# A change to a kernel

A Trainium2 kernel in Tile for eight cores. Each change is traced through the code before it is run; then its result is given, and at the end why.

## The inputs

From the reference program:

~~~python
kernel_name = 'mk_flamingo_gated_d1_seqx_r8_808dc8'
~~~

The reference program's inputs, by name, type and shape, before any split over the cores:

~~~text
x: bfloat16 [2, 512, 128]
ctx_1024: bfloat16 [2, 32, 128]
g_xattn: bfloat16 [1]
g_ffn: bfloat16 [1]
L0_xattn_Wq: bfloat16 [128, 128]
L0_xattn_bq: bfloat16 [128]
L0_xattn_Wk: bfloat16 [128, 128]
L0_xattn_bk: bfloat16 [128]
L0_xattn_Wv: bfloat16 [128, 128]
L0_xattn_bv: bfloat16 [128]
L0_xattn_Wo: bfloat16 [128, 128]
L0_ffn_Wg: bfloat16 [8, 128]
L0_ffn_W1: bfloat16 [8, 128, 512]
L0_ffn_b1: bfloat16 [8, 512]
L0_ffn_W2: bfloat16 [8, 512, 128]
L0_ffn_b2: bfloat16 [8, 128]
~~~

## The kernel

This version passes the check below.

~~~python
import numpy as np
import ml_dtypes
from concourse import mybir
import concourse.bass as bass
BF = mybir.dt.bfloat16
F32 = mybir.dt.float32
U32 = mybir.dt.uint32
ACT = mybir.ActivationFunctionType
ALU = mybir.AluOpType
AX = mybir.AxisListType
ENG = mybir.EngineType
def input_shard_spec():
    return {
        "x": (("core_a",), ("core_b", "hbm"), None),
        "ctx_1024": (("core_a",), None, None),
    }
def kernel(tc, ins, outs):
    with tc.sbuf_pool(name="sb", bufs=1) as sb, tc.psum_pool(name="ps", bufs=1) as ps:
        body(tc, ins, outs, sb, ps)
def body(tc, ins, outs, sb, ps):
    nc = tc.nc
    out = outs[0]
    x, ctx = ins["x"], ins["ctx_1024"]
    Wq, Wk, Wv, Wo = (ins["L0_xattn_" + n] for n in ("Wq", "Wk", "Wv", "Wo"))
    bq, bk, bv = (ins["L0_xattn_" + n] for n in ("bq", "bk", "bv"))
    Wg, W1, b1, W2, b2 = (ins["L0_ffn_" + n] for n in ("Wg", "W1", "b1", "W2", "b2"))
    V, A, P, T, SY = nc.vector, nc.scalar, nc.gpsimd, nc.tensor, nc.sync
    every = [sb.tile([128, 512], BF, name="every%d" % h) for h in range(2)]
    with tc.manual_schedule(engines={ENG.PE, ENG.Activation, ENG.DVE, ENG.Pool, ENG.SP}):
        def S(shape, dt, name):
            return sb.tile(shape, dt, name=name)
        def bank(n, dt, name):
            return ps.tile([128, 512 if dt == F32 else 1024], dt, name=name, offset=2048 * n)
        def mm(o, l, r, start, stop):
            return T.matmul(o, l, r, start=start, stop=stop, skip_group_check=True)
        x_sb = S([128, 128], BF, "x_sb")
        ctx_sb = S([128, 128], BF, "ctx_sb")
        wk_sb, wq_sb, wv_sb, wo_sb = (S([128, 128], BF, n) for n in ("wk_sb", "wq_sb", "wv_sb", "wo_sb"))
        bkc, bqc, bvc = (S([128, 1], BF, n) for n in ("bkc", "bqc", "bvc"))
        gc = S([128, 2], BF, "gc")
        BR = S([128, 512], BF, "BR")
        wg_sb = S([128, 128], BF, "wg_sb")
        b2s = S([128, 128], BF, "b2s")
        w1_sb = S([128, 8, 512], BF, "w1_sb")
        w2_sb = S([128, 8, 4, 128], BF, "w2_sb")
        dummy = S([128, 512], BF, "dummy")
        ident = S([128, 128], BF, "ident")
        perm = S([128, 2, 16, 4], BF, "perm")
        mask16 = S([128, 16], BF, "mask16")
        em = S([128, 4, 16], BF, "em")
        Gx = S([128, 128], BF, "Gx")
        eps, one = S([128, 1], F32, "eps"), S([128, 1], F32, "one")
        A.preload_act_table_set("natural_log_exp_and_others")
        V.memset(dummy[:], 0.0)
        V.memset(ident[:], 0.0)
        V.memset(perm[:], 0.0)
        V.memset(mask16[:], 1.0)
        V.memset(em[:], 1.0)
        V.memset(eps[:], 1e-5)
        V.memset(one[:], 1.0)
        V.memset(ctx_sb[32:64, :], 0.0)
        V.memset(ctx_sb[64:128, :], 0.0)
        V.memset(BR[:], 0.0)
        V.memset(wg_sb[:], 0.0)
        V.memset(b2s[:], 0.0)
        V.memset(Gx[:], 0.0)
        SY.dma_start(out=x_sb[:], in_=x[0])
        SY.dma_start(out=wk_sb[:], in_=Wk[:, :])
        SY.dma_start(out=ctx_sb[0:32, :], in_=ctx[0])
        SY.dma_start(out=wq_sb[:], in_=Wq[:, :])
        SY.dma_start(out=bkc[:], in_=bk[:].unsqueeze(1))
        SY.dma_start(out=bqc[:], in_=bq[:].unsqueeze(1))
        SY.dma_start(out=wv_sb[:], in_=Wv[:, :])
        SY.dma_start(out=gc[:, 0:1], in_=ins["g_xattn"][:].unsqueeze(0).to_broadcast([128, 1]))
        SY.dma_start(out=gc[:, 1:2], in_=ins["g_ffn"][:].unsqueeze(0).to_broadcast([128, 1]))
        SY.dma_start(out=wo_sb[:], in_=Wo[:, :])
        SY.dma_start(out=wg_sb[0:8, :], in_=Wg[:, :])
        SY.dma_start(out=BR[0:8, :], in_=b1[:, :])
        SY.dma_start(out=bvc[:], in_=bv[:].unsqueeze(1))
        for e in range(0, 8, 2):
            SY.dma_start(out=w1_sb[:, e:e + 2, :], in_=W1[e:e + 2].rearrange("e h i -> h e i"))
        SY.dma_start(out=b2s[0:8, :], in_=b2[:, :])
        for e in range(0, 8, 2):
            SY.dma_start(out=w2_sb[:, e:e + 2], in_=W2[e:e + 2].rearrange("e (p c) h -> p e c h", c=4))
        P.affine_select(out=ident[:], in_=ident[:], compare_op=ALU.not_equal, fill=1.0, base=0,
                        pattern=[[-1, 128]], channel_multiplier=1)
        P.affine_select(out=perm[:], in_=perm[:], compare_op=ALU.not_equal, fill=1.0, base=0,
                        pattern=[[-4, 2], [-8, 16], [-1, 4]], channel_multiplier=1)
        permf = perm[:].rearrange("p h a b -> p (h a b)")
        P.affine_select(out=mask16[:], in_=mask16[:], compare_op=ALU.is_ge, fill=0.0, base=0,
                        pattern=[[-8, 16]], channel_multiplier=1)
        P.affine_select(out=mask16[:], in_=mask16[:], compare_op=ALU.is_ge, fill=0.0, base=7,
                        pattern=[[8, 16]], channel_multiplier=-1)
        kmask = S([128, 16, 32], BF, "kmask")
        P.tensor_copy(kmask[:], mask16[:].unsqueeze(2).to_broadcast([128, 16, 32]))
        P.affine_select(out=em[:], in_=em[:], compare_op=ALU.is_ge, fill=0.0, base=0,
                        pattern=[[128, 4], [-32, 16]], channel_multiplier=1)
        P.affine_select(out=em[:], in_=em[:], compare_op=ALU.is_ge, fill=0.0, base=31,
                        pattern=[[-128, 4], [32, 16]], channel_multiplier=-1)
        ef = S([128, 4, 16, 8], BF, "ef")
        for j in range(4):
            P.tensor_copy(ef[:, j], em[:, j].unsqueeze(2).to_broadcast([128, 16, 8]))
        tgx, tgf = S([128, 1], F32, "tgx"), S([128, 1], F32, "tgf")
        P.tensor_scalar(tgx[:], gc[:, 0:1], 30.0, None, op0=ALU.min)
        P.tensor_scalar(tgf[:], gc[:, 1:2], 30.0, None, op0=ALU.min)
        cent = S([128, 128], BF, "cent")
        V.tensor_scalar(cent[:], ident[:], -1.0 / 128, None, op0=ALU.add)
        iota = S([128, 8], F32, "iota")
        P.iota(iota[:], pattern=[[1, 8]], base=0, channel_multiplier=0, allow_small_or_imprecise_dtypes=True)
        wb = bank(7, F32, "wb")
        def warm(k, n=512):
            for _ in range(k):
                mm(wb[:, 0:n], dummy[:, 0:128], dummy[:, 0:n], True, True)
        def sel(r, n):
            return ident[:, r:r + 1].to_broadcast([128, n])
        b1v = BR[:].rearrange("e (p c) -> e p c", c=4)
        hp = {}
        hbank = (5, 6, 7, 2, 3, 0, 4, 1)
        def prefill(e, cs=(0, 1, 2, 3)):
            first = e not in hp
            if first:
                hp[e] = bank(hbank[e], F32, "hp%d" % e)
            for c in cs:
                mm(hp[e][:, 128 * c:128 * c + 128], b1v[:, :, c], sel(e, 128), first and c == cs[0], False)
        warm(4)
        warm(2, 128)
        st1 = S([128, 6], F32, "st1")
        V.bn_stats(st1[:], x_sb[:])
        mv1 = S([128, 2], F32, "mv1")
        V.bn_aggr(mv1[:], st1[:])
        ln1 = S([128, 1], F32, "ln1")
        r1 = S([128, 1], BF, "r1")
        xc = S([128, 128], BF, "xc")
        V.tensor_scalar(xc[:], x_sb[:], mv1[:, 0:1], None, op0=ALU.subtract)
        t0 = bank(0, BF, "t0")
        T.transpose(t0[:, 0:128], wk_sb[:], ident[:])
        warm(1, 128)
        t1 = bank(3, BF, "t1")
        T.transpose(t1[:, 0:128], ctx_sb[:], ident[:])
        wkT = S([128, 128], BF, "wkT")
        A.activation(ln1[:], mv1[:, 1:2], ACT.Ln, bias=eps[:])
        A.copy(wkT[:], t0[:, 0:128])
        A.activation(r1[:], ln1[:], ACT.Exp, scale=-0.5)
        t3 = bank(1, F32, "t3")
        mm(t3[:, 0:128], xc[:], permf, True, True)
        warm(2, 128)
        t2 = bank(2, BF, "t2")
        T.transpose(t2[:, 0:128], wq_sb[:], ident[:])
        ctxT = S([128, 4, 32], BF, "ctxT")
        V.tensor_copy(ctxT[:], t1[:, 0:32].unsqueeze(1).to_broadcast([128, 4, 32]))
        wqT = S([128, 128], BF, "wqT")
        V.tensor_copy(wqT[:], t2[:, 0:128])
        xcT = S([128, 128], BF, "xcT")
        A.copy(xcT[:], t3[:, 0:128])
        kt = bank(0, F32, "kt")
        mm(kt[:, 0:32], wkT[:], ctxT[:, 0], True, True)
        rb = bank(4, F32, "rb")
        mm(rb[:, 0:128], r1[:].to_broadcast([128, 128]), permf, True, True)
        warm(3, 128)
        ktb = S([128, 32], BF, "ktb")
        A.activation(ktb[:], kt[:, 0:32], ACT.Identity, bias=bkc[:])
        rbs = S([128, 128], F32, "rbs")
        A.copy(rbs[:], rb[:, 0:128])
        q0 = bank(1, F32, "q0")
        mm(q0[:, 0:128], wqT[:], xcT[:], True, True)
        warm(3, 128)
        KB = S([128, 16, 32], BF, "KB")
        KBf = KB[:].rearrange("p h m -> p (h m)")
        def mask_k(i):
            V.tensor_tensor(KB[:, 8 * i:8 * i + 8], ktb[:].unsqueeze(1).to_broadcast([128, 8, 32]),
                            kmask[:, 8 * i:8 * i + 8], op=ALU.mult)
        mask_k(0)
        qT = S([128, 128], BF, "qT")
        V.tensor_tensor(qT[:], q0[:, 0:128], rbs[:], op=ALU.mult)
        mask_k(1)
        sA, sB = bank(2, F32, "sA"), bank(3, F32, "sB")
        sTA, sTB = bank(0, F32, "sTA"), bank(4, F32, "sTB")
        bqb = bqc[:].to_broadcast([128, 128])
        nm = S([128, 16], BF, "nm")
        pT = S([128, 512], BF, "pT")
        v4 = bank(6, F32, "v4")
        v4b = S([128, 128], BF, "v4b")
        A.activation(tgx[:], tgx[:], ACT.Exp, scale=2.0)
        for i, s in enumerate((sA, sB)):
            mm(s[:, 0:256], bqb, KBf[:, 256 * i:256 * i + 256], True, False)
            mm(s[:, 0:256], qT[:], KBf[:, 256 * i:256 * i + 256], False, True)
            if i == 0:
                t5 = bank(5, BF, "t5")
                T.transpose(t5[:, 0:128], wv_sb[:], ident[:])
                wvT = S([128, 128], BF, "wvT")
                A.copy(wvT[:], t5[:, 0:128])
            V.tensor_reduce(nm[:, 8 * i:8 * i + 8], s[:, 0:256].rearrange("p (h m) -> p h m", h=8), AX.X, ALU.max,
                            negate=True)
        for i, s in enumerate((sTA, sTB)):
            for j in range(2):
                k = 256 * i + 128 * j
                mm(s[:, 128 * j:128 * j + 128], KBf[:, k:k + 128], bqb, j == 0, False)
                mm(s[:, 128 * j:128 * j + 128], KBf[:, k:k + 128], qT[:], False, False)
                if i == 1 and j == 0:
                    mm(v4[:, 0:128], ctxT[:].rearrange("p j m -> p (j m)"), wvT[:], True, True)
        A.activation(tgx[:], tgx[:], ACT.Ln, bias=one[:])
        A.activation(tgx[:], tgx[:], ACT.Exp, scale=-1.0)
        A.copy(v4b[:], v4[:, 0:128])
        VB = S([128, 4, 128], BF, "VB")
        V.tensor_tensor(VB[:], v4b[:].unsqueeze(1).to_broadcast([128, 4, 128]),
                        ef[:].rearrange("p j h d -> p j (h d)"), op=ALU.mult)
        P.tensor_scalar(tgx[:], tgx[:], -2.0, 1.0, op0=ALU.mult, op1=ALU.add)
        for i, s in enumerate((sTA, sTB)):
            for h in range(8):
                p = 32 * (h % 4)
                T.matmul(s[p:p + 32, 128 * (h // 4):128 * (h // 4) + 128],
                         nm[:, 8 * i + h:8 * i + h + 1].to_broadcast([128, 32]), ident[:], start=False, stop=True,
                         tile_position=(0, p), skip_group_check=True)
            A.activation(pT[:, 256 * i:256 * i + 256], s[:, 0:256], ACT.Exp, scale=8 ** -0.5)
        xw = bank(5, F32, "xw")
        xtp, wgp, wop = xw[:, 384:512], xw[:, 0:64].bitcast(BF), xw[:, 128:384]
        T.transpose(wgp, wg_sb[:], ident[:])
        mm(xtp, x_sb[:], permf, True, False)
        mm(wop[:, 0:128], wo_sb[:], cent[:], False, False)
        mm(wop[:, 128:256], wo_sb[:], ident[:], False, False)
        wgT = S([128, 8], BF, "wgT")
        V.tensor_copy(wgT[:], wgp[:, 0:8])
        xT = S([128, 128], BF, "xT")
        prefill(2)
        x2c, x2r = bank(0, F32, "x2c"), bank(1, F32, "x2r")
        V.memset(x2c[:, 128:129], (128 * 1e-5) ** 0.5)
        A.activation(tgf[:], tgf[:], ACT.Exp, scale=2.0)
        smp, otp = bank(2, F32, "smp"), bank(3, F32, "otp")
        cw, b1c = S([128, 8], BF, "cw"), S([128, 8], F32, "b1c")
        for j in range(4):
            mm(smp[:, 0:128], ef[:, j].rearrange("p h d -> p (h d)"), pT[:, 128 * j:128 * j + 128], j == 0, j == 3)
        mm(v4[:, 256:264], cent[:], wgT[:], False, True)
        mm(v4[:, 272:280], b1v[:, :, 0], ident[:, 0:8], False, True)
        for j in range(4):
            mm(otp[:, 0:128], VB[:, j], pT[:, 128 * j:128 * j + 128], j == 0, j == 3)
        woT = S([128, 264], BF, "woT")
        V.tensor_scalar(woT[:, 0:256], wop[:, 0:256], tgx[:], None, op0=ALU.mult)
        V.tensor_copy(xT[:], xtp)
        V.tensor_copy(cw[:], v4[:, 256:264])
        lsm = S([128, 128], F32, "lsm")
        A.activation(lsm[:], smp[:, 0:128], ACT.Ln)
        rsm = S([128, 128], F32, "rsm")
        A.activation(rsm[:], lsm[:], ACT.Exp, scale=-1.0)
        A.activation(tgf[:], tgf[:], ACT.Ln, bias=one[:])
        A.activation(tgf[:], tgf[:], ACT.Exp, scale=-1.0)
        P.tensor_scalar(tgf[:], tgf[:], -2.0, 1.0, op0=ALU.mult, op1=ALU.add)
        hg = S([128, 1], F32, "hg")
        P.tensor_scalar(hg[:], tgf[:], 0.5, None, op0=ALU.mult)
        prefill(6)
        mm(v4[:, 264:272], wo_sb[:], cw[:], False, True)
        V.tensor_scalar(woT[:, 256:264], v4[:, 264:272], tgx[:], None, op0=ALU.mult)
        bvb = bvc[:].to_broadcast([128, 128])
        x2t = x2r[:, 256:384]
        mm(x2c[:, 0:128], xT[:], cent[:], True, False)
        mm(x2r[:, 0:128], xT[:], ident[:], True, False)
        mm(x2r[:, 128:136], xT[:], cw[:], False, False)
        mm(x2t, cent[:], xT[:], False, False)
        mm(x2c[:, 0:128], bvb, woT[:, 0:128], False, False)
        mm(x2t, woT[:, 0:128], bvb, False, False)
        prefill(3, (0, 1))
        mm(x2r[:, 0:136], bvb, woT[:, 128:264], False, False)
        oT = S([128, 128], BF, "oT")
        V.tensor_tensor(oT[:], otp[:, 0:128], rsm[:], op=ALU.mult)
        V.tensor_copy(b1c[:], v4[:, 272:280])
        mm(x2c[:, 0:128], oT[:], woT[:, 0:128], False, True)
        mm(x2r[:, 0:136], oT[:], woT[:, 128:264], False, False)
        mm(x2t, woT[:, 0:128], oT[:], False, True)
        prefill(3, (2, 3))
        sq = S([128, 129], F32, "sq")
        ss = S([128, 1], F32, "ss")
        A.activation(sq[:], x2c[:, 0:129], ACT.Square, accum_out=ss[:])
        lg = S([128, 8], F32, "lg")
        V.tensor_copy(lg[:], x2r[:, 128:136])
        x2ts = S([128, 128], F32, "x2ts")
        V.tensor_copy(x2ts[:], x2t)
        top = S([128, 8], F32, "top")
        V.max(top[:], lg[:])
        x2s = S([128, 128], F32, "x2s")
        V.tensor_copy(x2s[:], x2r[:, 0:128])
        ln2 = S([128, 1], F32, "ln2")
        r2 = S([128, 1], BF, "r2")
        A.activation(ln2[:], ss[:], ACT.Ln, scale=1.0 / 128)
        A.activation(r2[:], ln2[:], ACT.Exp, scale=-0.5)
        A.preload_act_table_set("gelu_and_others")
        prefill(0)
        prefill(5, (1, 2, 3))
        rb2 = hp[5][:, 0:128]
        mm(rb2, r2[:].to_broadcast([128, 128]), ident[:], False, True)
        prefill(1)
        prefill(4)
        idx = S([128, 8], U32, "idx")
        V.max_index(idx[:], top[:], lg[:])
        dl, dr = S([128, 1], F32, "dl"), S([128, 1], F32, "dr")
        V.tensor_scalar(dl[:], top[:, 0:1], top[:, 1:2], -0.5, op0=ALU.subtract, op1=ALU.mult)
        idf = S([128, 2], F32, "idf")
        V.tensor_copy(idf[:], idx[:, 0:2])
        xmT = S([128, 128], BF, "xmT")
        V.tensor_tensor(xmT[:], rb2, x2ts[:], op=ALU.mult)
        V.tensor_tensor(dr[:], dl[:], r2[:], op=ALU.mult)
        m1, md, ms, G0, G = (S([128, 8], F32, n) for n in ("m1", "md", "ms", "G0", "G"))
        V.tensor_scalar(m1[:], iota[:], idf[:, 0:1], None, op0=ALU.is_equal)
        V.scalar_tensor_tensor(md[:], iota[:], idf[:, 1:2], m1[:], op0=ALU.is_equal, op1=ALU.subtract)
        V.scalar_tensor_tensor(ms[:], iota[:], idf[:, 1:2], m1[:], op0=ALU.is_equal, op1=ALU.add)
        th = S([128, 1], F32, "th")
        A.activation(th[:], dr[:], ACT.Tanh)
        V.scalar_tensor_tensor(G0[:], md[:], th[:], ms[:], op0=ALU.mult, op1=ALU.add)
        V.tensor_scalar(G[:], G0[:], hg[:], None, op0=ALU.mult)
        V.tensor_scalar(Gx[:, 0:8], G0[:], hg[:], None, op0=ALU.mult)
        hT = {}
        def up(e):
            w1v = w1_sb[:, e, :].rearrange("k (p c) -> k p c", c=4)
            for c in range(4):
                mm(hp[e][:, 128 * c:128 * c + 128], w1v[:, :, c], xmT[:], False, c == 3)
            hT[e] = S([128, 512], BF, "hT%d" % e)
            A.activation(hT[e][:], hp[e][:], ACT.Gelu)
        acc = {}
        mine = S([128, 128], BF, "mine")
        ob = {}
        def exp(e):
            ob[e] = bank(hbank[e if e < 7 else 0], F32, "o%d" % e)
            for c in range(4):
                mm(ob[e][:, 0:128], hT[e][:, 128 * c:128 * c + 128], w2_sb[:, e, c], c == 0, c == 3)
        def gate(e, k):
            na = S([128, 128], F32, "acc%d" % e)
            V.scalar_tensor_tensor(na[:], ob[e][:, 0:128], G[:, e:e + 1], acc[k][:], op0=ALU.mult, op1=ALU.add)
            acc[k] = na
        V.tensor_copy(rb2, b1c[:, 5:6].to_broadcast([128, 128]))
        GT, b2c = S([128, 128], BF, "GT"), S([128, 128], F32, "b2c")
        acc["a"], acc["b"] = x2s, b2c
        up(0)
        up(1)
        prefill(7)
        up(2)
        up(3)
        exp(0)
        up(4)
        ob[1] = bank(hbank[1], F32, "o1")
        gtp = ob[1][:, 448:512].bitcast(BF)
        T.transpose(gtp, Gx[:], ident[:])
        gate(0, "a")
        for c in range(4):
            mm(ob[1][:, 0:128], hT[1][:, 128 * c:128 * c + 128], w2_sb[:, 1, c], c == 0, c == 3)
        V.tensor_copy(GT[:], gtp)
        gate(1, "a")
        up(5)
        exp(2)
        gate(2, "a")
        b2p = ob[0][:, 128:256]
        mm(b2p, GT[:], b2s[:], False, True)
        V.tensor_copy(b2c[:], b2p)
        up(6)
        exp(3)
        gate(3, "a")
        up(7)
        for e, k in ((4, "a"), (5, "b"), (6, "a"), (7, "b")):
            exp(e)
            gate(e, k)
        V.tensor_tensor(mine[:], acc["a"][:], acc["b"][:], op=ALU.add)
    with tc.collective(replica_groups=[list(range(8))], shared_outs=[e[:] for e in every], sems=2) as cc:
        for h in range(2):
            n = cc.remote_dma_broadcast_einops(every[h][:], mine[64 * h:64 * h + 64, :], remote_sem=cc.sems[h],
                                               repeat="R (a b) f -> S (R a) (b f)", sizes={"b": 4})
        for h in range(2):
            cc.wait_inc(cc.sems[h], n, acquire=[every[h][:]])
    of = out[:, :, :].flatten().rearrange("(p h f) -> h p f", p=128, h=2)
    nc.sync.dma_start(out=of[0], in_=every[0][:])
    nc.scalar.dma_start(out=of[1], in_=every[1][:])
~~~

## The check

Each version is built for the chip and then run in the instruction-level simulator with its race detector on. The run must end, and the outputs must be finite and agree with the reference within bounds. A version can fail by a data race, a semaphore race, a deadlock, NaN or inf, wrong values, a read of memory that it has not written, or a refusal by the build. The simulator fills memory that was never written with NaN and refuses most reads of bytes that still belong to an earlier tile. Tile gives a tile its slot at its first write; tiles of one tag take their slots in the order in which the code first writes them, while other ready work may be reordered; a deadlock over slots is found when the kernel is built.

## Change 1, to the kernel above

~~~diff
--- before.py
+++ after.py
@@ -29,8 +29,9 @@
     with tc.manual_schedule(engines={ENG.PE, ENG.Activation, ENG.DVE, ENG.Pool, ENG.SP}):
         def S(shape, dt, name):
             return sb.tile(shape, dt, name=name)
+        allb = ps.tile([128, 8, 512], F32, name="allb")
         def bank(n, dt, name):
-            return ps.tile([128, 512 if dt == F32 else 1024], dt, name=name, offset=2048 * n)
+            return allb[:, n] if dt == F32 else allb[:, n].bitcast(dt)
         def mm(o, l, r, start, stop):
             return T.matmul(o, l, r, start=start, stop=stop, skip_group_check=True)
         x_sb = S([128, 128], BF, "x_sb")
@@ -114,14 +115,14 @@
         def sel(r, n):
             return ident[:, r:r + 1].to_broadcast([128, n])
         b1v = BR[:].rearrange("e (p c) -> e p c", c=4)
-        hp = {}
-        hbank = (5, 6, 7, 2, 3, 0, 4, 1)
+        hbank = (4, 7, 0, 3, 6, 2, 5, 1)
+        groups = ((0, 1), (2, 3, 4), (5, 6), (7,))
+        hp = {e: allb[:, b] for e, b in enumerate(hbank)}
+        started = set()
         def prefill(e, cs=(0, 1, 2, 3)):
-            first = e not in hp
-            if first:
-                hp[e] = bank(hbank[e], F32, "hp%d" % e)
             for c in cs:
-                mm(hp[e][:, 128 * c:128 * c + 128], b1v[:, :, c], sel(e, 128), first and c == cs[0], False)
+                mm(hp[e][:, 128 * c:128 * c + 128], b1v[:, :, c], sel(e, 128), e not in started, False)
+                started.add(e)
         warm(4)
         warm(2, 128)
         st1 = S([128, 6], F32, "st1")
@@ -221,7 +222,7 @@
         wgT = S([128, 8], BF, "wgT")
         V.tensor_copy(wgT[:], wgp[:, 0:8])
         xT = S([128, 128], BF, "xT")
-        prefill(2)
+        prefill(1)
         x2c, x2r = bank(0, F32, "x2c"), bank(1, F32, "x2r")
         V.memset(x2c[:, 128:129], (128 * 1e-5) ** 0.5)
         A.activation(tgf[:], tgf[:], ACT.Exp, scale=2.0)
@@ -235,8 +236,8 @@
             mm(otp[:, 0:128], VB[:, j], pT[:, 128 * j:128 * j + 128], j == 0, j == 3)
         woT = S([128, 264], BF, "woT")
         V.tensor_scalar(woT[:, 0:256], wop[:, 0:256], tgx[:], None, op0=ALU.mult)
+        V.tensor_copy(cw[:], v4[:, 256:264])
         V.tensor_copy(xT[:], xtp)
-        V.tensor_copy(cw[:], v4[:, 256:264])
         lsm = S([128, 128], F32, "lsm")
         A.activation(lsm[:], smp[:, 0:128], ACT.Ln)
         rsm = S([128, 128], F32, "rsm")
@@ -246,7 +247,7 @@
         P.tensor_scalar(tgf[:], tgf[:], -2.0, 1.0, op0=ALU.mult, op1=ALU.add)
         hg = S([128, 1], F32, "hg")
         P.tensor_scalar(hg[:], tgf[:], 0.5, None, op0=ALU.mult)
-        prefill(6)
+        prefill(0)
         mm(v4[:, 264:272], wo_sb[:], cw[:], False, True)
         V.tensor_scalar(woT[:, 256:264], v4[:, 264:272], tgx[:], None, op0=ALU.mult)
         bvb = bvc[:].to_broadcast([128, 128])
@@ -257,7 +258,7 @@
         mm(x2t, cent[:], xT[:], False, False)
         mm(x2c[:, 0:128], bvb, woT[:, 0:128], False, False)
         mm(x2t, woT[:, 0:128], bvb, False, False)
-        prefill(3, (0, 1))
+        prefill(5, (1, 2))
         mm(x2r[:, 0:136], bvb, woT[:, 128:264], False, False)
         oT = S([128, 128], BF, "oT")
         V.tensor_tensor(oT[:], otp[:, 0:128], rsm[:], op=ALU.mult)
@@ -265,7 +266,7 @@
         mm(x2c[:, 0:128], oT[:], woT[:, 0:128], False, True)
         mm(x2r[:, 0:136], oT[:], woT[:, 128:264], False, False)
         mm(x2t, woT[:, 0:128], oT[:], False, True)
-        prefill(3, (2, 3))
+        prefill(5, (3,))
         sq = S([128, 129], F32, "sq")
         ss = S([128, 1], F32, "ss")
         A.activation(sq[:], x2c[:, 0:129], ACT.Square, accum_out=ss[:])
@@ -282,12 +283,13 @@
         A.activation(ln2[:], ss[:], ACT.Ln, scale=1.0 / 128)
         A.activation(r2[:], ln2[:], ACT.Exp, scale=-0.5)
         A.preload_act_table_set("gelu_and_others")
-        prefill(0)
-        prefill(5, (1, 2, 3))
+        prefill(6)
+        prefill(3)
+        prefill(4)
         rb2 = hp[5][:, 0:128]
         mm(rb2, r2[:].to_broadcast([128, 128]), ident[:], False, True)
-        prefill(1)
-        prefill(4)
+        prefill(2)
+        prefill(7)
         idx = S([128, 8], U32, "idx")
         V.max_index(idx[:], top[:], lg[:])
         dl, dr = S([128, 1], F32, "dl"), S([128, 1], F32, "dr")
@@ -311,13 +313,17 @@
             w1v = w1_sb[:, e, :].rearrange("k (p c) -> k p c", c=4)
             for c in range(4):
                 mm(hp[e][:, 128 * c:128 * c + 128], w1v[:, :, c], xmT[:], False, c == 3)
-            hT[e] = S([128, 512], BF, "hT%d" % e)
-            A.activation(hT[e][:], hp[e][:], ACT.Gelu)
+        def gelu(g):
+            h = S([128, len(g), 512], BF, "hT%d" % g[0])
+            b, st = hbank[g[0]], hbank[g[1]] - hbank[g[0]] if len(g) > 1 else 1
+            A.activation(h[:], allb[:, b:b + st * (len(g) - 1) + 1:st], ACT.Gelu)
+            for i, e in enumerate(g):
+                hT[e] = h[:, i]
         acc = {}
         mine = S([128, 128], BF, "mine")
         ob = {}
         def exp(e):
-            ob[e] = bank(hbank[e if e < 7 else 0], F32, "o%d" % e)
+            ob[e] = hp[e if e < 7 else 0]
             for c in range(4):
                 mm(ob[e][:, 0:128], hT[e][:, 128 * c:128 * c + 128], w2_sb[:, e, c], c == 0, c == 3)
         def gate(e, k):
@@ -329,30 +335,27 @@
         acc["a"], acc["b"] = x2s, b2c
         up(0)
         up(1)
-        prefill(7)
+        gelu(groups[0])
         up(2)
         up(3)
+        up(4)
+        gelu(groups[1])
+        up(5)
         exp(0)
-        up(4)
-        ob[1] = bank(hbank[1], F32, "o1")
-        gtp = ob[1][:, 448:512].bitcast(BF)
+        gtp = hp[1][:, 448:512].bitcast(BF)
         T.transpose(gtp, Gx[:], ident[:])
         gate(0, "a")
-        for c in range(4):
-            mm(ob[1][:, 0:128], hT[1][:, 128 * c:128 * c + 128], w2_sb[:, 1, c], c == 0, c == 3)
+        exp(1)
         V.tensor_copy(GT[:], gtp)
         gate(1, "a")
-        up(5)
-        exp(2)
-        gate(2, "a")
-        b2p = ob[0][:, 128:256]
+        up(6)
+        gelu(groups[2])
+        up(7)
+        gelu(groups[3])
+        b2p = hp[0][:, 128:256]
         mm(b2p, GT[:], b2s[:], False, True)
         V.tensor_copy(b2c[:], b2p)
-        up(6)
-        exp(3)
-        gate(3, "a")
-        up(7)
-        for e, k in ((4, "a"), (5, "b"), (6, "a"), (7, "b")):
+        for e, k in ((2, "a"), (3, "b"), (4, "a"), (5, "b"), (6, "a"), (7, "b")):
             exp(e)
             gate(e, k)
         V.tensor_tensor(mine[:], acc["a"][:], acc["b"][:], op=ALU.add)
~~~

### Trace

1. The hunks, in order.
   - Hunk 1: one PSUM tile `allb` [128, 8, 512] F32 replaces the placed bank tiles. `bank` returns `allb[:, n]`, bitcast for BF.
   - Hunk 2: new `hbank` (e0:4, e1:7, e2:0, e3:3, e4:6, e5:2, e6:5, e7:1), `groups`, an eager `hp`, and the `started` set.
   - Hunk 3: early prefill is now expert 1 (bank 7).
   - Hunk 4: the copies to `cw` and `xT` swap.
   - Hunks 5 to 8: the prefill order becomes 0, 5(1,2), 5(3), 6, 3, 4, `rb2`, 2, 7.
   - Hunk 9: `up` loses its Gelu. `gelu(g)` does one ACTIVATE over several banks, and `exp` uses `hp`.
   - Hunk 10: the tail order changes, and gate(3) moves to chain "b".

2. Space and shape of `allb`. 8 x 512 x 4 bytes is 16384 bytes per partition, which is all of PSUM. Does any other PSUM tile remain? Every other PSUM name comes from `bank` or `hp`, both views, so nothing competes for a slot. `allb[:, n]` begins at byte 2048n, so no view straddles a bank. The BF view is [128, 1024], and `t0[:, 0:128]` and `wgp` slice inside it.

3. With one tile there are no slot releases between, say, `t0`, `kt`, `sTA` and `x2c` in bank 0. What orders them? They are now accesses to overlapping bytes or the same bank of one tensor, and Tile derives RAW, WAR and WAW from access history and serializes two engines on one bank of a tensor. Program order for bank 0 is T.transpose t0, A.copy wkT, mm kt, A ktb, mm sTA, A pT, V.memset x2c, mm x2c, A sq, prefill(2). Each adjacent cross-engine pair carries an edge. Two TensorE writes keep queue order. The `tile_position=(0, p)` matmuls differ in column tile only, not row tile.

4. Is any prefill issued while its bank still holds live data?
   - prefill(1), bank 7: only `wb` was there. The last `warm(3, 128)` stands before the score loop, and `wb` is never read.
   - prefill(0), bank 4: `sTB` is read by the second `pT` activation, earlier in the code.
   - prefill(5, (1, 2)), bank 2: `smp` is read by `A.activation(lsm[:], smp[:, 0:128], ACT.Ln)`, earlier.
   - prefill(6), bank 5: `xw` is read by the copies to `wgT`, `woT` and `xT`, all earlier.
   - prefill(3), bank 3: `otp` is read into `oT`, earlier.
   - prefill(4), bank 6: the last read of `v4` is `V.tensor_copy(b1c[:], v4[:, 272:280])`, earlier.
   - prefill(2), bank 0: `x2c` is read by the Square, earlier.
   - prefill(7), bank 1: `x2r` is read into `lg`, `x2ts` and `x2s`, all earlier.
   No bank is reused by other data between its prefill and its `up`.

5. Start flags. For e=1, c=0: `e not in started` is True, then `started.add(1)`; c=1, 2, 3 give False. For e=5: c=1 is True, c=2 False, and the later call with c=3 False. Should the split call have restarted the group? No: `started` outlives the call. By the Trainium skill's PSUM page, the start clears the bits of the whole bank on the quadrants written, so columns of c=2, 3 are overwritten and then accumulate.

6. Bank 2, columns 0:128: `mm(rb2, ..., False, True)` finds clear bits, because c=1's start cleared the bank and nothing has written those columns since. It overwrites and sets them. V then forms `xmT` from `rb2`, and `V.tensor_copy(rb2, b1c[:, 5:6]...)` seeds b1 for c=0 with the bits set, so up(5) accumulates on it. prefill(5, (3,)) precedes `rb2`, and no matmul into bank 2 from `rb2` through up(5) has a start, so these bits stay set. Holds.

7. Swap of `cw` and `xT`. `cw` reads `v4[:, 256:264]`, written by an earlier matmul; `xT` reads `xtp`, also earlier. Consumers of both come after: `mm(v4[:, 264:272], wo_sb[:], cw[:]...)` and the x2 matmuls. The WAR on bank 6 from V's read to that matmul is a tracked edge, with no cycle.

8. Slices in `gelu`.
   - (0, 1): b=4, st=3, slice 4:8:3, banks 4 and 7.
   - (2, 3, 4): b=0, st=3, 0:7:3, banks 0, 3, 6.
   - (5, 6): b=2, st=3, 2:6:3, banks 2 and 5.
   - (7,): b=1, st=1, 1:2:1, bank 1.
   They match `hbank`. Shapes are [128, n, 512] on both sides. Is it legal for ScalarE? The largest free size is 1536, under the 4K PSUM limit, and the Trainium skill's advanced-details page allows one instruction to read several PSUM banks. The outer step is 1536 elements, inside the partition's row. The bf16 output goes to SBUF. Could the uneven stop (8-4 is not a multiple of 3) trouble the slicing? Indexing is NumPy-like, giving 2 elements; the printed lines show no contrary rule.

9. Are all columns read by each Gelu written? Each `up(e)` writes c=0..3, all 512 columns, and every member precedes its `gelu`: up(0), up(1), g0; up(2), up(3), up(4), g1; up(5), up(6), g2; up(7), g3.

10. Collisions beside the grouped reads. During g0 (4, 7) PE may write 0, 3, 6. During g1 (0, 3, 6) PE writes 2, then bank 4 for exp(0), which waits for g0's read. V's gate(0) reads bank 4. During g2 (2, 5) PE may work on banks 1, 4, 0, 3 and 6, and V on 7, 4, 0, 3 and 6. A tracker that treats the strided span as a range would only wait more, and edges always point backwards in code, so no cycle arises.

11. Bank 7 tail. `gtp` is columns 448:512 as BF, transposed after g0 read the bank. exp(1) starts at columns 0:128; its start clears bits, not data, so `gtp` survives. `V.tensor_copy(GT[:], gtp)` and gate(1) follow, each waiting on PE.

12. Bank 4 tail. exp(0) starts with c=0, clearing all bits and setting only columns 0:128. Does `mm(b2p, GT[:], b2s[:], False, True)` at columns 128:256 then add the stale pre-activation of e0? Its bits are clear, and no later write touched those columns, so it overwrites. It waits for gate(0) by the bank edge. exp(7) reuses `hp[0]` columns 0:128 after `b2c` is copied; gate(7) reads there.

13. Chains. `acc["b"]` is `b2c`, copied before gate(3, "b"). "a" takes 0, 1, 2, 4, 6 over `x2s`; "b" takes 3, 5, 7. All eight experts count once. `acc%d` and `hT0`, `hT2`, `hT5`, `hT7` are unique names, and the `hT` bytes total is as before. `hT[e] = h[:, i]` is set before each `exp(e)`.

14. Weighing. No fault was found. The riskiest new access is the strided multi-bank Gelu read of `allb`, closed by `allb[:, b:b + st * (len(g) - 1) + 1:st]` landing exactly on the group's banks, with same-tensor tracking ordering it. The residue of doubt is builder handling of an 8-bank tile and stepped slices. The forecast is a pass.

Verdict before the run: it passes the check (chance of passing: 87 in 100).

### Result

The version passed the check.

## Why change 1 passed

A near version deadlocked:

~~~text
concourse.bass_interp.DeadlockException: Deadlock detected!
Tile allb_189 (needed by I-306, InstMatmult from kernel.py::35) is waiting for a slot of tag 'offset=0 bytes=16384 bufs=1 align_bytes=32' of pool 'ps' (bufs=1); live tiles on the bytes of that tag's free slots: v4_252, xw_298.
If tiles on the same bytes must be live at the same time, give one of them other bytes, for example with offset= or a larger ring window.
Core 0, ins I-307, InstMatmult from kernel.py::35 deadlocked waiting for instruction I-306, InstMatmult from kernel.py::35 to start in instruction I-307
[cut]
~~~

From that version to this one:

~~~diff
--- before.py
+++ after.py
@@ -30,6 +30,7 @@
         def S(shape, dt, name):
             return sb.tile(shape, dt, name=name)
+        allb = ps.tile([128, 8, 512], F32, name="allb")
         def bank(n, dt, name):
-            return ps.tile([128, 512 if dt == F32 else 1024], dt, name=name, offset=2048 * n)
+            return allb[:, n] if dt == F32 else allb[:, n].bitcast(dt)
         def mm(o, l, r, start, stop):
             return T.matmul(o, l, r, start=start, stop=stop, skip_group_check=True)
@@ -117,5 +118,4 @@
         hbank = (4, 7, 0, 3, 6, 2, 5, 1)
         groups = ((0, 1), (2, 3, 4), (5, 6), (7,))
-        allb = ps.tile([128, 8, 512], F32, name="allb", offset=0)
         hp = {e: allb[:, b] for e, b in enumerate(hbank)}
         started = set()
~~~

The easiest break is the lifetime of `allb`, which covers all 16384 bytes of a PSUM partition, so it can have its slot only while no other tile lives in pool `ps`. Here `return allb[:, n] if dt == F32 else allb[:, n].bitcast(dt)` makes every scratch bank a view of that one tile. Its first write, `warm(4)` through `wb`, finds PSUM empty, and later bank reuse is ordered by accesses inside one tensor, not by slot release.

The near version kept separate `bank` tiles and placed `allb` over them with `offset=0`. The message says `allb_189`, needed by matmul I-306, waits for `v4_252` and `xw_298`, and I-307 waits for I-306. Line 35 of that version is the matmul in `mm`, and there only the `hp` views write `allb`, so I-306 is the opening matmul of `prefill(1)`, the first `hp` write; I-307 is likely the matmul behind it. Later on TensorE, in code order, stands `mm(v4[:, 256:264], cent[:], wgT[:], False, True)`. So `v4` cannot be released until work queued behind I-306 runs, and I-306 cannot start until `v4` is released. The rule comes from the message and the code: a tile's first write waits for the last use of the tiles written earlier on its bytes. The original kernel escaped because each `hp` tile claimed only its own 2048-byte bank. The near version gave no program, so nothing of it reaches a chip.

The trace in hindsight. One sentence is false as written: step 4 ends by saying that no bank is reused by other data between its prefill and its `up`, yet bank 2 holds `rb2` in columns 0:128 between `prefill(5, ...)` and `up(5)`. Step 6 treats that case correctly, so the verdict is untouched. Step 2 decided it: "every other PSUM name comes from `bank` or `hp`, both views, so nothing competes for a slot"; step 3 then moved the ordering to accesses within one tensor. The near run confirms that slot competition was the real danger, though step 14 ranked the strided Gelu read above it. Recounted and correct: 16384 bytes, the slices 4:8:3, 0:7:3 and 2:6:3, the 1536-element step, the start flags, and chains of five and three experts. Steps 8 and 10 leaned partly on unseen slicing and tracker behaviour; the pass settles both for the builder and the simulator only.

To carry over. When one tile is made to span all of PSUM, check that no separately allocated PSUM tile written earlier is still used by code after its first write, above all one whose last access is queued behind that write on the same engine.
